# Depthwise centre matmuls split into two 64-partition row halves, issued in two turns over the accumulator banks

A Trainium2 kernel in raw Bass, reviewed for correctness before it was run.

## The reference

~~~python
import numpy as np
import jax
import jax.numpy as jnp
def _softmax(x, axis=-1):
    return jax.nn.softmax(x, axis=axis)
def _gelu(x):
    return jax.nn.gelu(x, approximate=True)
def _silu(x):
    return jax.nn.silu(x)
def _sigmoid(x):
    return jax.nn.sigmoid(x)
def _layernorm(x, axis=-1, eps=1e-5):
    m = jnp.mean(x, axis=axis, keepdims=True)
    v = jnp.var(x, axis=axis, keepdims=True)
    return (x - m) / jnp.sqrt(v + eps)
def _scatter_add(tgt, idx, src, axis=0):
    return tgt.at[idx].add(src)
def _segment_sum(src, seg, n):
    return jax.ops.segment_sum(src, seg, n)
kernel_name = 'mk_conv_preact_d4_conv_nchw32_7b67e4'
def setup_inputs(seed: int = 0):
    np.random.seed(seed)
    _w = jnp.asarray
    def _rec_inputs():
        import jax
        import jax.numpy as jnp
        _gk = jax.random.key(seed)
        x = -0.0001329 + 0.9999 * jax.random.normal(jax.random.fold_in(_gk, 1), (8, 32, 384, 384), jnp.float32)
        return x
    x = _rec_inputs()
    def _L0_conv_setup():
        import jax, jax.numpy as jnp
        import numpy as np
        from jax import lax
        B, C, H, W = (16, 32, 384, 384)
        NK = 32
        K = 3
        HID = 128
        key = jax.random.key(seed)
        ks = jax.random.split(key, 5)
        x = jax.random.normal(ks[0], (B, C, H, W), dtype=jnp.float32)
        w1 = jax.random.normal(ks[1], (C, HID), dtype=jnp.float32) * (1.0 / np.sqrt(C))
        b1 = jnp.zeros((HID,), dtype=jnp.float32)
        w2 = jax.random.normal(ks[2], (HID, NK * K * K), dtype=jnp.float32) * (1.0 / np.sqrt(HID))
        b2 = jnp.zeros((NK * K * K,), dtype=jnp.float32)
        return {'x': x, 'w1': w1, 'b1': b1, 'w2': w2, 'b2': b2}
    _L0_conv_all = _L0_conv_setup()
    _L0_conv_in = {k: v for k, v in _L0_conv_all.items() if k in ('w1', 'b1', 'w2', 'b2', )}
    del _L0_conv_all
    def _L1_conv_setup():
        import jax, jax.numpy as jnp
        import numpy as np
        from jax import lax
        def ste_sign(t):
            return t + lax.stop_gradient(jnp.sign(t) - t)
        key = jax.random.key(seed)
        kx, kw = jax.random.split(key)
        x = jax.random.normal(kx, (8, 32, 384, 384), dtype=jnp.float32)
        W = jax.random.normal(kw, (32, 32, 3, 3), dtype=jnp.float32)
        return {'x': x, 'W': W}
    _L1_conv_all = _L1_conv_setup()
    _L1_conv_in = {k: v for k, v in _L1_conv_all.items() if k in ('W', )}
    del _L1_conv_all
    def _L2_conv_setup():
        import jax, jax.numpy as jnp
        import numpy as np
        from jax import lax
        B, C, H, W = (16, 32, 384, 384)
        NK = 32
        K = 3
        HID = 128
        key = jax.random.key(seed)
        ks = jax.random.split(key, 5)
        x = jax.random.normal(ks[0], (B, C, H, W), dtype=jnp.float32)
        w1 = jax.random.normal(ks[1], (C, HID), dtype=jnp.float32) * (1.0 / np.sqrt(C))
        b1 = jnp.zeros((HID,), dtype=jnp.float32)
        w2 = jax.random.normal(ks[2], (HID, NK * K * K), dtype=jnp.float32) * (1.0 / np.sqrt(HID))
        b2 = jnp.zeros((NK * K * K,), dtype=jnp.float32)
        return {'x': x, 'w1': w1, 'b1': b1, 'w2': w2, 'b2': b2}
    _L2_conv_all = _L2_conv_setup()
    _L2_conv_in = {k: v for k, v in _L2_conv_all.items() if k in ('w1', 'b1', 'w2', 'b2', )}
    del _L2_conv_all
    def _L3_conv_setup():
        import jax, jax.numpy as jnp
        import numpy as np
        from jax import lax
        B, C, H, W = (16, 32, 384, 384)
        NK = 32
        K = 3
        HID = 128
        key = jax.random.key(seed)
        ks = jax.random.split(key, 5)
        x = jax.random.normal(ks[0], (B, C, H, W), dtype=jnp.float32)
        w1 = jax.random.normal(ks[1], (C, HID), dtype=jnp.float32) * (1.0 / np.sqrt(C))
        b1 = jnp.zeros((HID,), dtype=jnp.float32)
        w2 = jax.random.normal(ks[2], (HID, NK * K * K), dtype=jnp.float32) * (1.0 / np.sqrt(HID))
        b2 = jnp.zeros((NK * K * K,), dtype=jnp.float32)
        return {'x': x, 'w1': w1, 'b1': b1, 'w2': w2, 'b2': b2}
    _L3_conv_all = _L3_conv_setup()
    _L3_conv_in = {k: v for k, v in _L3_conv_all.items() if k in ('w1', 'b1', 'w2', 'b2', )}
    del _L3_conv_all
    return {
        "x": x,
        "L0_conv_w1": _L0_conv_in["w1"],
        "L0_conv_b1": _L0_conv_in["b1"],
        "L0_conv_w2": _L0_conv_in["w2"],
        "L0_conv_b2": _L0_conv_in["b2"],
        "L1_conv_W": _L1_conv_in["W"],
        "L2_conv_w1": _L2_conv_in["w1"],
        "L2_conv_b1": _L2_conv_in["b1"],
        "L2_conv_w2": _L2_conv_in["w2"],
        "L2_conv_b2": _L2_conv_in["b2"],
        "L3_conv_w1": _L3_conv_in["w1"],
        "L3_conv_b1": _L3_conv_in["b1"],
        "L3_conv_w2": _L3_conv_in["w2"],
        "L3_conv_b2": _L3_conv_in["b2"],
    }
def reference(x, L0_conv_w1, L0_conv_b1, L0_conv_w2, L0_conv_b2, L1_conv_W, L2_conv_w1, L2_conv_b1, L2_conv_w2, L2_conv_b2, L3_conv_w1, L3_conv_b1, L3_conv_w2, L3_conv_b2):
    import jax
    import jax.numpy as jnp
    def _L0_conv_ref(x, w1, b1, w2, b2):
        import jax, jax.numpy as jnp
        import numpy as np
        from jax import lax
        B, C, H, W = (16, 32, 384, 384)
        NK = 32
        K = 3
        HID = 128
        b, c, h, w = x.shape
        pooled = x.mean(axis=(2, 3))
        hdn = jax.nn.relu(pooled @ w1 + b1)
        kernels = (hdn @ w2 + b2).reshape(b, NK, K, K)
        xg = x[:, :NK].reshape(1, b * NK, h, w)
        wgt = kernels.reshape(b * NK, 1, K, K)
        pad = K // 2
        out = lax.conv_general_dilated(xg, wgt, window_strides=(1, 1), padding=[(pad, pad), (pad, pad)], feature_group_count=b * NK, dimension_numbers=('NCHW', 'OIHW', 'NCHW'))
        return out.reshape(b, NK, h, w)
    def _L1_conv_ref(x, W):
        import jax, jax.numpy as jnp
        import numpy as np
        from jax import lax
        def ste_sign(t):
            return t + lax.stop_gradient(jnp.sign(t) - t)
        xb = ste_sign(x)
        wb = ste_sign(W)
        out = lax.conv_general_dilated(xb, wb, window_strides=(1, 1), padding=[(1, 1), (1, 1)], dimension_numbers=('NCHW', 'OIHW', 'NCHW'))
        return out
    def _L2_conv_ref(x, w1, b1, w2, b2):
        import jax, jax.numpy as jnp
        import numpy as np
        from jax import lax
        B, C, H, W = (16, 32, 384, 384)
        NK = 32
        K = 3
        HID = 128
        b, c, h, w = x.shape
        pooled = x.mean(axis=(2, 3))
        hdn = jax.nn.relu(pooled @ w1 + b1)
        kernels = (hdn @ w2 + b2).reshape(b, NK, K, K)
        xg = x[:, :NK].reshape(1, b * NK, h, w)
        wgt = kernels.reshape(b * NK, 1, K, K)
        pad = K // 2
        out = lax.conv_general_dilated(xg, wgt, window_strides=(1, 1), padding=[(pad, pad), (pad, pad)], feature_group_count=b * NK, dimension_numbers=('NCHW', 'OIHW', 'NCHW'))
        return out.reshape(b, NK, h, w)
    def _L3_conv_ref(x, w1, b1, w2, b2):
        import jax, jax.numpy as jnp
        import numpy as np
        from jax import lax
        B, C, H, W = (16, 32, 384, 384)
        NK = 32
        K = 3
        HID = 128
        b, c, h, w = x.shape
        pooled = x.mean(axis=(2, 3))
        hdn = jax.nn.relu(pooled @ w1 + b1)
        kernels = (hdn @ w2 + b2).reshape(b, NK, K, K)
        xg = x[:, :NK].reshape(1, b * NK, h, w)
        wgt = kernels.reshape(b * NK, 1, K, K)
        pad = K // 2
        out = lax.conv_general_dilated(xg, wgt, window_strides=(1, 1), padding=[(pad, pad), (pad, pad)], feature_group_count=b * NK, dimension_numbers=('NCHW', 'OIHW', 'NCHW'))
        return out.reshape(b, NK, h, w)
    def _gn(v, G=16, eps=1e-5):
        B_, C_, H_, W_ = v.shape
        g = v.reshape(B_, G, C_ // G, H_, W_)
        m = jnp.mean(g, axis=(2, 3, 4), keepdims=True)
        s = jnp.var(g, axis=(2, 3, 4), keepdims=True)
        return ((g - m) / jnp.sqrt(s + eps)).reshape(v.shape)
    def _ln_c(v, eps=1e-6):
        m = jnp.mean(v, axis=1, keepdims=True)
        s = jnp.var(v, axis=1, keepdims=True)
        return (v - m) / jnp.sqrt(s + eps)
    def _ln_t(v, eps=1e-5):
        m = jnp.mean(v, axis=-1, keepdims=True)
        s = jnp.var(v, axis=-1, keepdims=True)
        return (v - m) / jnp.sqrt(s + eps)
    def _to_tokens(v):
        B_, C_, H_, W_ = v.shape
        return v.reshape(B_, C_, H_ * W_).transpose(0, 2, 1)
    def _from_tokens(t, like):
        B_, C_, H_, W_ = like.shape
        return t.transpose(0, 2, 1).reshape(B_, C_, H_, W_)
    x = x + _L0_conv_ref(_gn(x), L0_conv_w1, L0_conv_b1, L0_conv_w2, L0_conv_b2)
    x = x + _L1_conv_ref(_gn(x), L1_conv_W)
    x = x + _L2_conv_ref(_gn(x), L2_conv_w1, L2_conv_b1, L2_conv_w2, L2_conv_b2)
    x = x + _L3_conv_ref(_gn(x), L3_conv_w1, L3_conv_b1, L3_conv_w2, L3_conv_b2)
    return x
_drawn_inputs = setup_inputs
def setup_inputs(seed=0):
    import zlib
    import numpy as np
    out = dict(_drawn_inputs(seed))
    spreads = {'L0_conv_b1': (0.0, 0.1),
     'L0_conv_b2': (0.0, 0.1),
     'L2_conv_b1': (0.0, 0.736),
     'L2_conv_b2': (0.0, 0.497),
     'L3_conv_b1': (0.0, 0.712),
     'L3_conv_b2': (0.0, 0.469)}
    factors = {'L2_conv_w1': 64.0, 'L2_conv_w2': 4.727, 'L3_conv_w1': 64.0, 'L3_conv_w2': 4.706}
    for name, (base, spread) in spreads.items():
        noise = np.random.default_rng([zlib.crc32(name.encode()), seed]).standard_normal(out[name].shape)
        drawn = base * np.exp(spread * noise) if base else spread * noise
        out[name] = jnp.asarray(drawn.astype(out[name].dtype))
    for name, factor in factors.items():
        out[name] = (out[name] * factor).astype(out[name].dtype)
    return out
~~~

## The kernel before

This version passed the check below.

Parts that the change does not touch are left out, as marked.

~~~python
from contextlib import ExitStack
import numpy as np
import concourse.bass as bass
from concourse import mybir
from concourse.alu_op_type import AluOpType as ALU
ACT = mybir.ActivationFunctionType
AX = mybir.AxisListType
F32 = mybir.dt.float32
F16 = mybir.dt.float16
F8 = mybir.dt.float8e4
U8 = mybir.dt.uint8
B, C, H, W = 8, 32, 384, 384
HID = 128
TAPS = 9
S = 16
R = 8
CH = 1
P = S * CH * R
HV = C // CH
G = H // R
WS = W // S
N = G * WS
THIRDS = 3
KN = N // THIRDS
LAYERS = 4
DENSE = 1
DEPTHWISE = [0, 2, 3]
ND = len(DEPTHWISE)
GN_EPS = 1e-5
PAIRS = C // 2
BATCH_PAIRS = 2
BATCHES = PAIRS // BATCH_PAIRS
BATCH_CH = 2 * BATCH_PAIRS
HALO_SLOTS = 3
W_CHUNKS = 2
TOP, BOTTOM, LEFT, RIGHT, CORNERS, ONES_ROW = 0, 16, 32, 40, 48, 52
HALF = P // 2
SP_COPIES = 8
POOL_COPIES = 8
SUBS = 32
WINDOWS = 6
WROWS = G // WINDOWS
WN = WROWS * WS
PITCH = WS + 1
PLANE = (WROWS + 2) * PITCH
STAGED = (G + 2) * PITCH
GROUPS = 4
D_SLOTS = 3
D_HALVES = 2
D_CH = C // D_HALVES
A_HALO = 0
A_W = A_HALO + HALO_SLOTS * BATCH_PAIRS * N * 4
A_JUNK = A_W + W_CHUNKS * (BATCH_CH + BATCH_PAIRS) * P * 4
A_STAGE = A_JUNK + N * 2
A_END = A_STAGE + 2 * (BATCH_CH * STAGED + 4)
SIGN_BYTES = SUBS * PLANE + 64
A_SIGN = 0
A_DSTAGE = A_SIGN + 2 * SIGN_BYTES
A_D = A_DSTAGE + SUBS * WN * 2
A_DENSE_END = A_D + D_SLOTS * D_CH * WN * 2
ARENA = max(A_END, A_DENSE_END)
STAGE_BYTES = BATCH_CH * STAGED + 4
C_ONES = 0
C_SEL = C_ONES + P
C_OUTSIDE = C_SEL + ND * P
C_INSIDE = C_OUTSIDE + 4
C_DENSE = C_INSIDE + 4
C_KEPT = C_DENSE + 16 * TAPS
C_MASKS = C_KEPT
M_TY, M_TX = 3 * R, 3 * P
MASKS = 2 * (M_TY + M_TX) + 1
C_ALL = C_MASKS + MASKS
def places():
    p = np.arange(P)
    center = [(q % R, q // R) for q in p]
    halo = {}
    for base in (0, HALF):
        for j in range(S):
            halo[base + TOP + j] = (-1, j)
# ... lines 80 to 86 left out
def shape_constants():
# ... lines 88 to 106 left out
    for p, place in halo.items():
        taps_masks(p, place, second)
    for base in (0, HALF):
        at = base + ONES_ROW
        cst[at, second:second + R] = 1.0
# ... lines 112 to 119 left out
    for q in range(P):
        a, b = q // 64, q // 32 % 2
        for a_out in range(2):
            for b_out in range(2):
                for kind in range(4):
                    di = (1 if a_out else -1) if kind in (1, 3) else 0
                    dj = (1 if b_out else -1) if kind in (2, 3) else 0
                    dy, dx = 2 * di + a - a_out, 2 * dj + b - b_out
                    if abs(dy) <= 1 and abs(dx) <= 1:
                        dense[q, a_out, b_out, kind, dy + 1, dx + 1] = 1.0
    cst[:, C_DENSE:C_KEPT] = dense.reshape(P, -1)
# ... lines 131 to 139 left out
def conv_preact_kernel(nc, x, w1, b1, w2, b2, w_dense, consts, out):
    ctx = ExitStack()
    with ctx:
        def sb(name, shape, dt):
            return ctx.enter_context(nc.sbuf_tensor(name, shape, dt))
        def sem(name):
            return ctx.enter_context(nc.semaphore(name))
# ... lines 147 to 176 left out
        acc = ctx.enter_context(nc.psum_tensor("acc", [P, 8, 512], F32))
        signs = nc.dram_tensor("signs", [P, C, STAGED], F8, kind="Internal").ap()
        dense_out = nc.dram_tensor("dense_out", [WINDOWS, P, C, WN], F16, kind="Internal").ap()
# ... lines 180 to 182 left out
        w_all = arena[:, A_W // 4:A_JUNK // 4]
        w_center = w_all[:, 0:W_CHUNKS * BATCH_CH * P].rearrange("p (k c m) -> p k c m", k=W_CHUNKS, c=BATCH_CH)
        w_halo = w_all[:, W_CHUNKS * BATCH_CH * P:].rearrange("p (k q m) -> p k q m", k=W_CHUNKS, q=BATCH_PAIRS)
        junk = part(A_JUNK, 2 * N, F8).rearrange("p (k n) -> p k n", k=2)
# ... lines 187 to 194 left out
        ones = cst[:, C_ONES:C_ONES + P]
        ps_gmean = acc[:, 6, 0:C]
        ps_half = acc[:, 6, C:2 * C]
        ps_var = acc[:, 5, 0:C]
        ps_sign = acc[:, 6, 3 * C:3 * C + PAIRS]
        ps_taps = acc[:, 7, 0:C * TAPS]
        spread_c = acc[:, 7, C * TAPS:C * TAPS + BATCH_CH * 3 * R].rearrange("p (c x i) -> p c x i", x=3, i=R)
        spread_h = acc[:, 7, C * TAPS + BATCH_CH * 3 * R:C * TAPS + (BATCH_CH + BATCH_PAIRS) * 3 * R]\
            .rearrange("p (q x i) -> p q x i", x=3, i=R)
        params_in = sem("params_in")
# ... lines 205 to 221 left out
        halo_w_ready = sem("halo_w_ready")
        acc_full = [sem(f"acc_full{k}") for k in range(THIRDS)]
        acc_free = [sem(f"acc_free{k}") for k in range(THIRDS)]
        halo_sides = [sem(f"halo_sides{k}") for k in range(HALO_SLOTS)]
        halo_corners = [sem(f"halo_corners{k}") for k in range(HALO_SLOTS)]
# ... lines 227 to 244 left out
        LINEAR = [(TOP, S, 7, R, -WS), (BOTTOM, S, 0, R, WS), (LEFT, R, (S - 1) * R, 1, -1), (RIGHT, R, 0, 1, 1)]
        CORNER = [(CORNERS, 1, P - 1, 1, -WS - 1), (CORNERS + 1, 1, R - 1, 1, -WS + 1),
                  (CORNERS + 2, 1, (S - 1) * R, 1, WS - 1), (CORNERS + 3, 1, 0, 1, WS + 1)]
        def copy_halo(eng, kinds, bt, done):
            slot, first = bt % HALO_SLOTS, bt % BATCHES * BATCH_CH
            for row, n, source, step, move in kinds:
                size = N - abs(move)
                d0, s0 = max(-move, 0), max(move, 0)
                for odd in range(2):
                    at = odd * HALF + row
                    eng.dma_start(
                        halo[at:at + n, slot, :, d0:d0 + size],
                        y[source:source + (n - 1) * step + 1:step, first + odd:first + odd + 3:2, s0:s0 + size])\
                        .then_inc(done[slot], 16)
        def wait_halo_source(eng, bt):
            d, b = bt // BATCHES, bt % BATCHES
            s, li = d // ND, d % ND
            if bt >= HALO_SLOTS:
                eng.wait_ge(acc_full[THIRDS - 1], 2 * BATCH_PAIRS * (bt - HALO_SLOTS + 1))
            if li == 0:
                eng.wait_ge(loaded[b], 16 * (s + 1))
# ... lines 266 to 269 left out
            else:
                eng.wait_ge(acc_free[THIRDS - 1], (d - 1) * PAIRS + (b + 1) * BATCH_PAIRS)
        block = ctx.enter_context(nc.Block())
        @block.sync
        def _(sp):
            def load(s, b):
                at = slice(b * BATCH_CH, (b + 1) * BATCH_CH)
                sp.dma_start(y[:, at, :].rearrange("p c n -> p (c n)"),
                             x[s, :, at].rearrange("p c g w -> p (c g w)")).then_inc(loaded[b], 16)
            def store(s, b):
                at = slice(b * BATCH_CH, (b + 1) * BATCH_CH)
                sp.wait_ge(acc_free[THIRDS - 1], ((s * ND + ND - 1) * BATCHES + b + 1) * BATCH_PAIRS)
                sp.dma_start(out[s, :, at].rearrange("p c g w -> p (c g w)"),
                             y[:, at, :].rearrange("p c n -> p (c n)")).then_inc(stored[b], 16)
# ... lines 284 to 304 left out
            def load_dense(s, w):
                for k in range(2):
                    sp.wait_ge(d_written[k], 64 * (s * WINDOWS + w + 1))
                for half in range(D_HALVES):
                    n = w * D_HALVES + half
                    if n >= D_SLOTS:
                        sp.wait_ge(d_added, s * (WINDOWS * D_HALVES - 1) + n - D_SLOTS + 1)
                    for i in range(R):
                        p2 = (i % 2) * 64 + (i // 2) * S
                        sp.dma_start(
                            d_in[i:i + (S - 1) * R + 1:R, n % D_SLOTS].rearrange("p c n -> p (c n)"),
                            dense_out[w, p2:p2 + S, half * D_CH:(half + 1) * D_CH, :].rearrange("p c n -> p (c n)"))\
                            .then_inc(d_loaded[n % D_SLOTS], 16)
            for b in range(BATCHES):
# ... lines 319 to 322 left out
            for s in range(B):
# ... lines 324 to 329 left out
                write_signs(s, BATCHES - 1)
                sp.wait_ge(acc_full[THIRDS - 1], 2 * (s * ND + 1) * PAIRS)
                for k in range(2):
                    sp.wait_ge(sign_out[k], 16 * R * (BATCHES // 2) * (s + 1))
# ... lines 334 to 359 left out
        def _(pool):
# ... lines 361 to 370 left out
            def border(bt):
                d, b = bt // BATCHES, bt % BATCHES
                slot, turn = bt % HALO_SLOTS, bt // HALO_SLOTS + 1
                pool.wait_ge(fill_ready, d + 1)
                pool.wait_ge(halo_sides[slot], 16 * SP_COPIES * turn)
                pool.wait_ge(halo_corners[slot], 16 * POOL_COPIES * turn)
                for kinds in ((0, 1), (2, 3)):
                    for q in range(BATCH_PAIRS):
                        of = halo[:, slot, q]
                        by_patch = of.rearrange("p (g w) -> p g w", w=WS)
                        strips = (of[:, 0:WS], of[:, N - WS:N], by_patch[:, :, 0], by_patch[:, :, WS - 1])
# ... lines 382 to 393 left out
            for s in range(B):
                for li in range(ND):
                    first = (s * ND + li) * BATCHES
                    if li == 1:
                        for n in range(WINDOWS * D_HALVES - 1):
                            w, half = n // D_HALVES, n % D_HALVES
                            uses = s * (WINDOWS * D_HALVES // D_SLOTS) + n // D_SLOTS + 1
                            pool.wait_ge(d_loaded[n % D_SLOTS], 16 * R * uses)
                            at = y[:, half * D_CH:(half + 1) * D_CH, w * WN:(w + 1) * WN]
                            nc.gpsimd.tensor_tensor(at, d_in[:, n % D_SLOTS], at, ALU.add).then_inc(d_added, 1)
                        for b in range(HALO_SLOTS):
                            corners(first + b)
                    if li == 1 or s == 0 and li == 0:
                        border(first)
                        border(first + 1)
                    else:
                        border(first + 1)
                    if li == 2 and s < B - 1:
                        nc.gpsimd.memset(arena[:, A_STAGE // 4:(A_STAGE + 2 * STAGE_BYTES) // 4], 0.0)\
                            .then_inc(stage_clean, 1)
                    follows = li == 1 or li == 2 and s < B - 1
                    for b in range(BATCHES):
                        if b + HALO_SLOTS < BATCHES or follows:
                            corners(first + b + HALO_SLOTS)
                        if b + 2 < BATCHES or b + 2 == BATCHES and follows:
                            border(first + b + 2)
        @block.scalar
        def _(act):
# ... lines 422 to 438 left out
            def channel_stats(c):
                link(nc.scalar.activation(junk[:, 0], y[:, c, :], ACT.Identity, scale=1.0 / N,
                                          accum_out=mean[:, c:c + 1], saturate=False))
                nc.scalar.activation(junk[:, 1], y[:, c, :], ACT.Square, bias=mean[:, c:c + 1], scale=-1.0,
                                     accum_out=nvar[:, c:c + 1], saturate=False).then_inc(act_stat, 1)
            def x_stats(s):
                for c in act_channels(s, 0):
# ... lines 446 to 450 left out
            def pair_sum(s, g):
                act.wait_ge(acc_free[THIRDS - 1], s * ND * PAIRS + g + 1)
                for c in (2 * g, 2 * g + 1):
                    last = nc.scalar.activation(junk[:, c % 2], y[:, c, :], ACT.Identity, scale=1.0 / N,
                                                accum_out=sum0[:, c:c + 1], saturate=False)
                last.then_inc(sum0_ready, 1)
                if g == 0:
                    act.wait_ge(sum0_ready, s * PAIRS + 1)
            def pair_signs(s, g):
# ... lines 460 to 468 left out
                for c in range(2):
                    to = stage[b % 2][:, g % BATCH_PAIRS * 2 + c, 1:1 + G, 0:WS]
                    last = nc.scalar.activation(to, y[:, 2 * g + c, :].rearrange("p (g w) -> p g w", w=WS),
                                                ACT.Sign, bias=neg_mean[:, g:g + 1], saturate=False)
                last.then_inc(sign_ready, 1)
            def dense(s):
                for w in range(WINDOWS):
                    for bi in range(GROUPS):
                        n = (s * WINDOWS + w) * GROUPS + bi
                        half = bi // 2
                        if bi % 2 == 0:
                            act.wait_ge(d_written[half], 64 * (s * WINDOWS + w))
                        for part_ in range(2):
                            act.wait_ge(dense_full, 4 * n + 2 * (part_ + 1))
                            bank = 4 * (n % 2) + 2 * part_
                            to = d_stage[:, bi * 8 + part_ * 4:bi * 8 + part_ * 4 + 4, :]
                            nc.scalar.activation(to.rearrange("p u n -> p (u n)"), acc[:, bank:bank + 2, 0:KN],
                                                 ACT.Copy).then_inc(dense_seen, 1)
                        if bi % 2 == 1:
                            act.wait_ge(dense_seen, 2 * (n + 1))
                            for a in range(2):
                                for b in range(2):
                                    q, p2 = 64 * a + 32 * b, 64 * a + b + 32 * half
                                    act.dma_start(
                                        dense_out[w, p2:p2 + 31:2].rearrange("u c n -> c u n"),
                                        d_stage[q:q + 32, half * 16:(half + 1) * 16, :]).then_inc(d_written[half], 16)
                for k in range(2):
                    act.wait_ge(d_written[k], 64 * WINDOWS * (s + 1))
# ... lines 497 to 502 left out
            for s in range(B):
# ... lines 504 to 512 left out
                for c in act_channels(s, 2):
                    act.wait_ge(acc_free[THIRDS - 1], (d + 1) * PAIRS + c // 2 + 1)
                    channel_stats(c)
                root(d + 2)
# ... lines 517 to 519 left out
        def _(dve):
# ... lines 521 to 529 left out
            nc.vector.tensor_copy(masks[:], raw_masks).then_inc(masks_ready, 1)
            nc.vector.memset(acc[:, 7, :], 0.0)
            dve.wait_ge(dense_in, 16 * 4)
            link(nc.vector.tensor_scalar(term, raw, 0.0, None, ALU.is_lt))
            link(nc.vector.scalar_tensor_tensor(raw, raw, 0.0, term, ALU.is_gt, ALU.subtract))
            for a in range(2):
                for b in range(2):
                    for kind in range(4):
                        n = C_DENSE + ((a * 2 + b) * 4 + kind) * TAPS
                        link(nc.vector.tensor_tensor(term3, raw3, cst[:, n:n + TAPS].unsqueeze(1)
                                                     .to_broadcast([P, C, TAPS]), ALU.mult))
                        at = (2 * a + b) * C
                        to = wd_center[:, at:at + C] if kind == 0 else wd_side[:, a, b, kind - 1, :]
                        link(nc.vector.tensor_reduce(spread[:], term3, AX.X, ALU.add))
                        link(nc.vector.tensor_copy(to, spread[:], saturate=False))
            dve.sem_inc(setup_done, 2)
            mask = {"c": (masks[:, 0:M_TY], masks[:, M_TY:M_TY + M_TX]),
                    "h": (masks[:, M_TY + M_TX:2 * M_TY + M_TX], masks[:, 2 * M_TY + M_TX:2 * (M_TY + M_TX)])}
            shift_mask = masks[:, MASKS - 1:MASKS]
            def by_row(of, src, to, n):
                for ty in range(3):
                    if ty > 0:
                        link(ins)
                    ins = nc.vector.copy_predicated(
                        to, mask[of][0][:, ty * R:(ty + 1) * R].unsqueeze(1).unsqueeze(1).to_broadcast([P, n, 3, R]),
                        src[:, :, 3 * ty:3 * ty + 3].unsqueeze(3).to_broadcast([P, n, 3, R]))
                return ins
            def by_column(of, src, to, n):
                for tx in range(3):
                    if tx > 0:
                        link(ins)
                    ins = nc.vector.copy_predicated(
                        to.rearrange("p c (j i) -> p c j i", i=R),
                        mask[of][1][:, tx * P:(tx + 1) * P].rearrange("p (j i) -> p j i", i=R).unsqueeze(1)
                        .to_broadcast([P, n, S, R]),
                        src[:, :, tx, :].unsqueeze(2).to_broadcast([P, n, S, R]))
                return ins
            def center_weights(chunk, parts=1):
                slot = chunk % W_CHUNKS
                link(by_row("c", taps[:, chunk * BATCH_CH:(chunk + 1) * BATCH_CH, :], spread_c, BATCH_CH))
                step = BATCH_CH // parts
                for c in range(0, BATCH_CH, step):
                    by_column("c", spread_c[:, c:c + step], w_center[:, slot, c:c + step], step)\
                        .then_inc(center_ready, BATCH_PAIRS // parts)
            def halo_weights(chunk):
                slot = chunk % W_CHUNKS
                link(by_row("h", halo_taps[:, chunk * BATCH_PAIRS:(chunk + 1) * BATCH_PAIRS, :], spread_h, BATCH_PAIRS))
                by_column("h", spread_h, w_halo[:, slot], BATCH_PAIRS).then_inc(halo_w_ready, BATCH_PAIRS)
            def channel_stats(c):
                parts = dense_stats[:, 0, 0:THIRDS, :]
                for k in range(THIRDS):
                    last = nc.vector.bn_stats(parts[:, k, :], y[:, c, k * KN:(k + 1) * KN])
                link(last)
                both = dense_stats[:, 0, THIRDS, 0:2]
                link(nc.vector.bn_aggr(both, parts.rearrange("p k s -> p (k s)")))
                nc.vector.tensor_copy(mean[:, c:c + 1], both[:, 0:1])
                link(nc.vector.tensor_scalar(nvar[:, c:c + 1], both[:, 1:2], float(N), None, ALU.mult))
                dve.sem_inc(dve_stat, 1)
            def head(d):
                li = d % ND
                dve.wait_ge(means_ready, d + 1)
                link(nc.vector.tensor_tensor(dev[:], mean[:], ps_gmean, ALU.subtract))
                link(nc.vector.scalar_tensor_tensor(spread[:], dev[:], float(N), dev[:], ALU.mult, ALU.mult))
                nc.vector.tensor_tensor(spread[:], spread[:], nvar[:], ALU.add).then_inc(spread_ready, 1)
                link(nc.vector.tensor_copy(gmean[:], ps_gmean))
                link(nc.vector.scalar_tensor_tensor(pooled[:], ps_half, 2.0, gmean[:], ALU.mult, ALU.subtract))
                nc.vector.tensor_tensor(fill[:], cst[:, C_OUTSIDE:C_OUTSIDE + 4].unsqueeze(2).to_broadcast([P, 4, PAIRS]),
                                        gmean[:, 0:C:2].unsqueeze(1).to_broadcast([P, 4, PAIRS]), ALU.mult)\
                    .then_inc(fill_ready, 1)
                if li == 1:
                    nc.vector.memset(w_all, 0.0)
                dve.wait_ge(group_var_ready, d + 1)
                nc.vector.tensor_scalar(var[:], ps_var, 1.0 / N, GN_EPS, ALU.mult, ALU.add).then_inc(var_ready, 1)
                dve.wait_ge(std_ready, d + 1)
                link(nc.vector.reciprocal(rstd[:], std[:]))
                link(nc.vector.scalar_tensor_tensor(newton[:], rstd[:], -0.5, rstd[:], ALU.mult, ALU.mult))
                link(nc.vector.tensor_tensor(newton[:], newton[:], var[:], ALU.mult))
                link(nc.vector.scalar_tensor_tensor(rstd[:], newton[:], 1.5, rstd[:], ALU.add, ALU.mult))
                link(nc.vector.tensor_tensor(pooled[:], pooled[:], rstd[:], ALU.mult))
                link(nc.vector.scalar_tensor_tensor(newton[:], w1_sb[:, li, :], 1.0, pooled[:], ALU.mult, ALU.mult,
                                                    accum_out=hid_sum[:]))
                nc.vector.tensor_scalar(hidden[:], hid_sum[:].to_broadcast([HID, P]), b1_sb[:, li:li + 1], 0.0,
                                        ALU.add, ALU.max).then_inc(hidden_ready, 1)
                dve.wait_ge(taps_ready, d + 1)
                by_tap = ps_taps.rearrange("p (c t) -> p c t", t=TAPS)
                link(nc.vector.tensor_tensor(taps[:, 0:BATCH_CH], by_tap[:, 0:BATCH_CH],
                                             rstd[:, 0:BATCH_CH].unsqueeze(2).to_broadcast([P, BATCH_CH, TAPS]),
                                             ALU.mult))
                center_weights(0, BATCH_PAIRS)
                for odd in range(2):
                    at = slice(odd * HALF, (odd + 1) * HALF)
                    ins = nc.vector.tensor_tensor(
                        halo_taps[at], by_tap[at, odd:C:2, :],
                        rstd[at, odd:C:2].unsqueeze(2).to_broadcast([HALF, PAIRS, TAPS]), ALU.mult)
                link(ins)
                link(nc.vector.tensor_reduce(tap_sum[:], halo_taps[:], AX.X, ALU.add))
                link(nc.vector.scalar_tensor_tensor(shift[:], tap_sum[:], -1.0, gmean[:, 0:C:2], ALU.mult, ALU.mult))
                link(nc.vector.copy_predicated(
                    halo_taps[:], shift_mask.unsqueeze(2).to_broadcast([P, PAIRS, TAPS]),
                    shift[:].unsqueeze(2).to_broadcast([P, PAIRS, TAPS])))
                halo_weights(0)
                nc.vector.tensor_tensor(taps[:, BATCH_CH:], by_tap[:, BATCH_CH:],
                                        rstd[:, BATCH_CH:].unsqueeze(2).to_broadcast([P, C - BATCH_CH, TAPS]),
                                        ALU.mult).then_inc(dve_link, 1)
                links[0] += 1
                dve.wait_ge(dve_link, links[0])
            def evict(n, g):
                for k in range(THIRDS):
                    dve.wait_ge(acc_full[k], 2 * (n + 1))
                    at = y[:, 2 * g:2 * g + 2, k * KN:(k + 1) * KN]
                    nc.vector.tensor_tensor(at, acc[:, 2 * k:2 * k + 2, 0:KN], at, ALU.add).then_inc(acc_free[k], 1)
            def depthwise(d):
                head(d)
                for g in range(PAIRS):
                    evict(d * PAIRS + g, g)
                    chunk = g // BATCH_PAIRS + 1
                    if chunk < BATCHES:
                        if g % BATCH_PAIRS == 0:
                            center_weights(chunk)
                        else:
                            halo_weights(chunk)
            def window_stats(w, half):
                for c in range(half * D_CH, (half + 1) * D_CH):
                    last = nc.vector.bn_stats(dense_stats[:, c, w, :], y[:, c, w * WN:(w + 1) * WN])
                return last
            def dense(s):
                adds = WINDOWS * D_HALVES - 1
                for w in range(WINDOWS - 1):
                    for half in range(D_HALVES):
                        dve.wait_ge(d_added, s * adds + w * D_HALVES + half + 1)
                        window_stats(w, half)
                w, n = WINDOWS - 1, WINDOWS * D_HALVES - 1
                dve.wait_ge(d_loaded[n % D_SLOTS], 16 * R * (s + 1) * (WINDOWS * D_HALVES // D_SLOTS))
                nc.vector.memset(acc[:, 7, C * TAPS:C * TAPS + (BATCH_CH + BATCH_PAIRS) * 3 * R], 0.0)
                at = y[:, D_CH:C, w * WN:(w + 1) * WN]
                nc.vector.tensor_tensor(at, d_in[:, n % D_SLOTS], at, ALU.add).then_inc(d_added_last, 1)
                dve.wait_ge(d_added_last, s + 1)
                window_stats(w, 1)
                dve.wait_ge(d_added, (s + 1) * adds)
                link(window_stats(w, 0))
                of = dense_stats[:].rearrange("p c w (e k) -> p c (w e) k", k=3)
                means, spreads = of[:, :, :, 1], of[:, :, :, 2]
                link(nc.vector.tensor_reduce(mean[:], means, AX.X, ALU.add))
                link(nc.vector.tensor_scalar(mean[:], mean[:], 1.0 / (2 * WINDOWS), None, ALU.mult))
                link(nc.vector.tensor_tensor(means, means, mean[:].unsqueeze(2).to_broadcast([P, C, 2 * WINDOWS]),
                                             ALU.subtract))
                link(nc.vector.scalar_tensor_tensor(means, means, float(WN // 2), means, ALU.mult, ALU.mult))
                link(nc.vector.tensor_tensor(spreads, spreads, means, ALU.add))
                link(nc.vector.tensor_reduce(nvar[:], spreads, AX.X, ALU.add))
                dve.sem_inc(dve_stat, C)
            for c in dve_channels(0, 0):
                dve.wait_ge(loaded[c // BATCH_CH], 16)
                channel_stats(c)
            for s in range(B):
                for li in range(ND):
                    if li == 1:
                        dense(s)
                    depthwise(s * ND + li)
                    if li == 1:
                        for c in dve_channels(s, 2):
                            dve.wait_ge(acc_free[THIRDS - 1], (s * ND + li + 1) * PAIRS)
                            channel_stats(c)
                if s < B - 1:
                    for c in dve_channels(s + 1, 0):
                        dve.wait_ge(loaded[c // BATCH_CH], 16 * (s + 2))
                        channel_stats(c)
        @block.tensor
        def _(pe):
            pe.wait_ge(setup_done, 2)
            def both(src):
                pairs = src[:].rearrange("p (g e) -> p g e", e=2)
                return [pairs[:, :, e].unsqueeze(2).to_broadcast([P, PAIRS, 2]) for e in range(2)]
            def group_sums(to, src):
                for e, cols in enumerate(both(src)):
                    last = nc.tensor.matmul(to, ones, cols, start=e == 0, stop=e == 1)
                return last
            def head(d):
                s, li = d // ND, d % ND
                pe.wait_ge(act_stat, stat_count(act_channels, s, li))
                pe.wait_ge(dve_stat, stat_count(dve_channels, s, li))
                group_sums(ps_gmean, mean)
                nc.tensor.matmul(ps_half, ones, mean[:], start=True, stop=True).then_inc(means_ready, 1)
                pe.wait_ge(spread_ready, d + 1)
                group_sums(ps_var, spread).then_inc(group_var_ready, 1)
                nc.tensor.matmul(ps_taps, cst[:, C_SEL + li * P:C_SEL + (li + 1) * P], b2_sb[:], start=True, stop=False)
                pe.wait_ge(hidden_ready, d + 1)
                nc.tensor.matmul(ps_taps, hidden[:], w2_sb[:, li, :], start=False, stop=True).then_inc(taps_ready, 1)
            def sign_mean(s, g):
                pe.wait_ge(sum0_ready, s * PAIRS + g + 1)
                if g > 0:
                    pe.wait_ge(neg_seen, s * PAIRS + g)
                for e in range(2):
                    last = nc.tensor.matmul(ps_sign[:, g:g + 1], ones, sum0[:, 2 * g + e:2 * g + e + 1],
                                            start=e == 0, stop=e == 1)
                last.then_inc(neg_sum_ready, 1)
            def depthwise(d):
                head(d)
                for g in range(PAIRS):
                    n, chunk = d * PAIRS + g, g // BATCH_PAIRS
                    slot, q = chunk % W_CHUNKS, g % BATCH_PAIRS
                    bt = d * BATCHES + chunk
                    if d % ND == 0 and g > 1:
                        sign_mean(d // ND, g - 2)
                    pe.wait_ge(center_ready, n + 1)
                    for k in range(THIRDS):
                        if n > 0:
                            pe.wait_ge(acc_free[k], n)
                        for odd in range(2):
                            nc.tensor.matmul(acc[:, 2 * k + odd, 0:KN], w_center[:, slot, 2 * q + odd, :],
                                             y[:, 2 * g + odd, k * KN:(k + 1) * KN], start=True, stop=False)
                    pe.wait_ge(halo_w_ready, n + 1)
                    pe.wait_ge(border_done, bt + 1)
                    for k in range(THIRDS):
                        for odd in range(2):
                            at = slice(odd * HALF, (odd + 1) * HALF)
                            nc.tensor.matmul(acc[:, 2 * k + odd, 0:KN], w_halo[at, slot, q, :],
                                             halo[at, bt % HALO_SLOTS, q, k * KN:(k + 1) * KN],
                                             start=False, stop=True).then_inc(acc_full[k], 1)
                if d % ND == 0:
                    for g in (PAIRS - 2, PAIRS - 1):
                        sign_mean(d // ND, g)
            def source(w, bi, bj, count, di, dj):
                row, col = bi + di, bj + dj
                up, left = row // GROUPS, col // 8
                at = ((row % GROUPS) * 8 + col % 8) * PLANE + (1 + up) * PITCH + left
                planes = sign_in[w % 2][:, at:at + count * PLANE].rearrange("p (u n) -> p u n", u=count)
                return planes[:, :, 0:WROWS * PITCH].rearrange("p u (g w) -> p u g w", w=PITCH)[:, :, :, 0:WS]
            def dense(s):
                for k in range(THIRDS):
                    pe.wait_ge(acc_free[k], (s * ND + 1) * PAIRS)
                pe.wait_ge(neg_seen, (s + 1) * PAIRS)
                for w in range(WINDOWS):
                    pe.wait_ge(sign_loaded[w % 2], 64 * (s * (WINDOWS // 2) + w // 2 + 1))
                    for bi in range(GROUPS):
                        n = (s * WINDOWS + w) * GROUPS + bi
                        if n >= 2:
                            pe.wait_ge(dense_seen, 2 * (n - 1))
                        first = 4 * (n % 2)
                        for t in range(4):
                            for kind in range(3):
                                for a in range(2):
                                    for b in range(2):
                                        di = (1 if a else -1) if kind != 1 else 0
                                        dj = (1 if b else -1) if kind != 0 else 0
                                        at = slice(64 * a + 32 * b, 64 * a + 32 * b + 32)
                                        split = t == 0 and dj < 0 or t == 3 and dj > 0
                                        for u in range(2) if split else (0,):
                                            count = 1 if split else 2
                                            nc.tensor.matmul(
                                                acc[at, first + t, u * WN:(u + count) * WN], wd_side[:, a, b, kind, :],
                                                source(w, bi, 2 * t + u, count, di, dj), start=kind == 0, stop=False)
                        for t in range(4):
                            nc.tensor.matmul(acc[:, first + t, 0:KN], wd_center[:], source(w, bi, 2 * t, 2, 0, 0),
                                             start=False, stop=True).then_inc(dense_full, 1)
            for s in range(B):
                for li in range(ND):
                    if li == 1:
                        dense(s)
                    depthwise(s * ND + li)
def kernel(**inputs):
    import concourse.bacc as bacc
    from concourse.bass_utils import run_bass_kernel_spmd
    def lay(a):
        return np.ascontiguousarray(a)
    xs = np.asarray(inputs["x"]).reshape(B, HV, CH, G, R, WS, S).transpose(0, 6, 2, 4, 1, 3, 5)
    arrays = {"x": lay(xs).reshape(B, P, HV, G, WS)}
    for n, name in enumerate(("L0", "L2", "L3")):
        for part in ("w1", "b1", "w2", "b2"):
            arrays[f"{part}_{n}"] = lay(inputs[f"{name}_conv_{part}"])
    arrays["w_dense"] = lay(np.asarray(inputs["L1_conv_W"]).reshape(C, C, TAPS).transpose(1, 0, 2)).reshape(C, C * TAPS)
    arrays["consts"] = shape_constants()
    nc = bacc.Bacc("TRN2", target_bir_lowering=False, num_devices=1)
    aps = {name: nc.dram_tensor(name, a.shape, mybir.dt.from_np(a.dtype), kind="ExternalInput").ap()
           for name, a in arrays.items()}
    out = nc.dram_tensor("out", (B, P, HV, G, WS), F32, kind="ExternalOutput").ap()
    conv_preact_kernel(nc, aps["x"], *([aps[f"{part}_{n}"] for n in range(3)] for part in ("w1", "b1", "w2", "b2")),
                       aps["w_dense"], aps["consts"], out)
    r = run_bass_kernel_spmd(nc, [arrays], core_ids=[0])
    got = r.results[0]["out"].reshape(B, S, CH, R, HV, G, WS).transpose(0, 4, 2, 5, 3, 6, 1)
    return lay(got).reshape(B, C, H, W)
~~~

## The change

Each centre matmul of a depthwise layer contracted all 128 partitions into one bank. The new loop contracts partitions 0–63 and 64–127 separately, so that two matmuls on different row halves of the PE array can run side by side. In the first turn half 0 opens the even bank and half 1 the odd bank of each third. In the second turn the halves swap banks and accumulate, and the halo matmuls close the sums as before.

~~~diff
--- before.py
+++ after.py
@@ -730,14 +730,18 @@
                     bt = d * BATCHES + chunk
                     if d % ND == 0 and g > 1:
                         sign_mean(d // ND, g - 2)
                     pe.wait_ge(center_ready, n + 1)
-                    for k in range(THIRDS):
-                        if n > 0:
-                            pe.wait_ge(acc_free[k], n)
-                        for odd in range(2):
-                            nc.tensor.matmul(acc[:, 2 * k + odd, 0:KN], w_center[:, slot, 2 * q + odd, :],
-                                             y[:, 2 * g + odd, k * KN:(k + 1) * KN], start=True, stop=False)
+                    for turn in range(2):
+                        for k in range(THIRDS):
+                            if turn == 0 and n > 0:
+                                pe.wait_ge(acc_free[k], n)
+                            for half in range(2):
+                                odd = half ^ turn
+                                at = slice(half * HALF, (half + 1) * HALF)
+                                nc.tensor.matmul(acc[:, 2 * k + odd, 0:KN], w_center[at, slot, 2 * q + odd, :],
+                                                 y[at, 2 * g + odd, k * KN:(k + 1) * KN],
+                                                 start=turn == 0, stop=False)
                     pe.wait_ge(halo_w_ready, n + 1)
                     pe.wait_ge(border_done, bt + 1)
                     for k in range(THIRDS):
                         for odd in range(2):
~~~

## The check

The check is the build for the chip, then a run in the instruction-level simulator with its race detector on. The run must end, and the outputs must be finite and agree with the reference within bounds. The ways it can end:

A. it passes
B. a data race: two accesses to the same memory (SBUF, PSUM or DRAM) that nothing orders, a PSUM bank conflict among them
C. a semaphore race: a wait that different increments can meet, or an increment or clear that is not ordered with a wait and can change what the wait sees
D. deadlock or hang: instructions wait on each other for ever, whether the build finds the cycle, the simulator stops, or the run times out
E. NaN or inf turns up in an output or on the way
F. wrong values: finite, but they differ from the reference by more than the check allows
G. a read of memory that was never written or still holds another tile's data, or an access out of bounds
H. the build refuses the kernel: no space, an operand or instruction that the hardware rules do not allow, or a check of the builder such as low-precision accumulation
I. the chip stops the program with an error

## The review, before the run

**Coverage of the sum.** With `odd = half ^ turn`, turn 0 issues (half 0, bank 2k) and (half 1, bank 2k+1). Turn 1 issues (half 0, bank 2k+1) and (half 1, bank 2k). Each bank gets both halves once. Weights and data use the same `at` and channel `2 * q + odd` / `2 * g + odd`, so the two partial products add up to the old K=128 product.

**PSUM flags.** `start=turn == 0` is true once per bank and pair, on its first matmul. The stationary slice is [64, 128], so M is still 128. The opening matmul therefore clears and writes all four quadrants over the 384 columns. Turn 1 and the halo matmul find their bits set and add. No other group opens in banks 0–5 in between: `sign_mean` writes bank 6 and comes before the centre loop.

**Row tiles on one bank (least trusted place).** The Trainium skill's PSUM page says different row tiles must not write one bank at the same time. This code now has that pattern.
- Half 0 visits banks 0, 2, 4, 1, 3, 5, then 0, 2, 4 in the halo loop.
- Half 1 visits banks 1, 3, 5, 0, 2, 4, then 1, 3, 5.
- Bank 1 is written at position 1 by half 1 and at position 6 by half 0. Bank 0 is written at positions 0 and 7, then by the halo at 12.
- The closest two writes of one bank from different halves are five instructions apart.
- The skill's tensor engine page says matmuls start and end in program order. With two row halves only neighbours can overlap.
- Neighbours across the seams are banks 5 and 1 (positions 5, 6) and banks 4 and 0 (positions 11, 12). All differ.

Had `turn` been the inner loop, position 1 (half 1, bank 1) would have been followed at once by half 0 on bank 1. The remaining risk is a detector that treats row tiles as unordered streams.

**acc_free.** `if turn == 0 and n > 0: pe.wait_ge(acc_free[k], n)` precedes the first write to banks 2k and 2k+1. DVE adds one per third per pair, so value n means evictions 0..n-1 are done. Turn 1 follows in PE order and needs no second wait.

**acc_full.** Only halo matmuls increment it: two per third per pair, against `dve.wait_ge(acc_full[k], 2 * (n + 1))`. The counts are unchanged. Every centre matmul of both turns precedes them on PE, so `evict` cannot overwrite `y` before it is read.

**Weights.** One `center_ready` wait covers both turns, since `by_column` writes all partitions of a pair's weights before incrementing. A slot is rewritten two chunks later, after an eviction that followed its last reader.

**Other PSUM users.** `ps_var` in bank 5 is read by DVE before `center_ready` rises for the layer, as before. The dense layer still waits for all `acc_free` before it starts.

**Deadlock.** Turn 0 waits on all three thirds of the previous pair's eviction. The old loop also did so before its first halo matmul. No new cycle appears.

**Operands and build.** Base partitions 0 and 64 with K=64, M=128 and 384 columns are what the halo matmuls already use, with weights from the same `w_all`. Groups mixing K=128 and K=64 already passed. One output is 384 × 4 = 1536 bytes, within a 2 KiB bank.

**Names and reads.** `half`, `turn` and `at` are local, and the halo loop sets `odd` and `at` again. All 128 partitions of `y` and `w_center` were read before, so no new unwritten bytes are touched.

**Numerics.** Only the fp32 summation order changes. Rounding could flip a few signs near the mean in the dense layer, but the earlier version carried the same exposure.

Chances: A 84%, B 7%, C 1%, D 1%, E 1%, F 3%, G 1%, H 1%, I 1%.

Forecast: A

## The result

The version failed with a data race.

~~~text
PsumBankConflict: PSUM bank conflict (core 0): PE WRITE(acc) and the earlier PE WRITE(acc) both use PSUM bank 1, partitions 0-31, and nothing orders them: the earlier instruction is PE instruction #9 and engine PE is only synchronized with PE instructions through #7. PSUM collision: two Tensor Engine matmuls from different row tiles (stationary operands at SBUF partitions 64 and 0, tiling mode 64x128) write the same PSUM bank quadrant (partitions 0-127 and 0-127) without ordering. The PE array runs different row tiles of one tiling mode concurrently; on trn2 this is NRT error 1004 (PSUM_COLLISION) at 4 or more fp32 columns per matmul and silently wrong sums at 1-2 columns. Order the two with a semaphore wait, or put them on different banks. (neuron-cc's scheduler fences such pairs, in a pass concourse does not run; Tile serializes the accesses to each PSUM bank.)
Prior Instruction I-23103 :  PE Matmult out=[dt.float32@acc_set+512:[[4096, 128], [1, 384]]] in=[dt.float32@y_set+2360448:[[36864, 64], [1, 384]], dt.float32@arena_set+756608:[[11712, 64], [1, 128]]] start_tensor_calc=True stop_tensor_calc=False tile_size=(64, 128) tile_position=(64, 0) 
Current Instruction I-23108 :  PE Matmult out=[dt.float32@acc_set+512:[[4096, 128], [1, 384]]] in=[dt.float32@y_set+1152:[[36864, 64], [1, 384]], dt.float32@arena_set+7040:[[11712, 64], [1, 128]]] start_tensor_calc=False stop_tensor_calc=False tile_size=(64, 128) tile_position=(0, 0) 
~~~

## The repair

A later version passed the same check. Against the failing version:

~~~diff
--- before.py
+++ after.py
@@ -215,18 +215,19 @@
         group_var_ready = sem("group_var_ready")
         var_ready = sem("var_ready")
         std_ready = sem("std_ready")
         fill_ready = sem("fill_ready")
         hidden_ready = sem("hidden_ready")
         taps_ready = sem("taps_ready")
         center_ready = sem("center_ready")
         halo_w_ready = sem("halo_w_ready")
         acc_full = [sem(f"acc_full{k}") for k in range(THIRDS)]
+        half_added = [sem(f"half_added{k}") for k in range(THIRDS)]
         acc_free = [sem(f"acc_free{k}") for k in range(THIRDS)]
         halo_sides = [sem(f"halo_sides{k}") for k in range(HALO_SLOTS)]
         halo_corners = [sem(f"halo_corners{k}") for k in range(HALO_SLOTS)]
         border_done = sem("border_done")
         ring_ready = sem("ring_ready")
         stage_clean = sem("stage_clean")
         sum0_ready = sem("sum0_ready")
         neg_sum_ready = sem("neg_sum_ready")
         neg_seen = sem("neg_seen")
@@ -727,29 +728,32 @@
                 for g in range(PAIRS):
                     n, chunk = d * PAIRS + g, g // BATCH_PAIRS
                     slot, q = chunk % W_CHUNKS, g % BATCH_PAIRS
                     bt = d * BATCHES + chunk
                     if d % ND == 0 and g > 1:
                         sign_mean(d // ND, g - 2)
                     pe.wait_ge(center_ready, n + 1)
                     for turn in range(2):
                         for k in range(THIRDS):
-                            if turn == 0 and n > 0:
+                            if turn == 1:
+                                pe.wait_ge(half_added[k], 4 * n + 2)
+                            elif n > 0:
                                 pe.wait_ge(acc_free[k], n)
                             for half in range(2):
                                 odd = half ^ turn
                                 at = slice(half * HALF, (half + 1) * HALF)
                                 nc.tensor.matmul(acc[:, 2 * k + odd, 0:KN], w_center[at, slot, 2 * q + odd, :],
                                                  y[at, 2 * g + odd, k * KN:(k + 1) * KN],
-                                                 start=turn == 0, stop=False)
+                                                 start=turn == 0, stop=False).then_inc(half_added[k], 1)
                     pe.wait_ge(halo_w_ready, n + 1)
                     pe.wait_ge(border_done, bt + 1)
                     for k in range(THIRDS):
+                        pe.wait_ge(half_added[k], 4 * n + 4)
                         for odd in range(2):
                             at = slice(odd * HALF, (odd + 1) * HALF)
                             nc.tensor.matmul(acc[:, 2 * k + odd, 0:KN], w_halo[at, slot, q, :],
                                              halo[at, bt % HALO_SLOTS, q, k * KN:(k + 1) * KN],
                                              start=False, stop=True).then_inc(acc_full[k], 1)
                 if d % ND == 0:
                     for g in (PAIRS - 2, PAIRS - 1):
                         sign_mean(d // ND, g)
             def source(w, bi, bj, count, di, dj):
~~~

## Which parts matter

Each of these was run through the same check:

- only the part of the repair at lines 224 to 224 (from `acc_free = [sem(f"acc_free{k}") for k in range(THIRDS)]`) of the failing version: failed with a data race, as before
- the repair without its part at lines 736 to 736 (from `if turn == 0 and n > 0:`) of the failing version: failed with a data race, as before
- the repair without its part at lines 743 to 743 (from `start=turn == 0, stop=False)`) of the failing version: deadlocked ("DeadlockException: Deadlock detected! / simulate(): machine quiescent with 41 timeline(s) still parked — deadlock: /   core 0 I-13506: parked on SemWait { wait: SyncWait { sync_type: semaphore, id: 133, ant_name: Some("acc_full0"), wait_mode: sem_ge_imm, wait_value: Some(2), wait_reg: None }, receive_overhead_ns: 7 }")
- the repair without its part at lines 747 to 747 (from `for odd in range(2):`) of the failing version: failed with a data race, as before

## Why

The new loop makes both 64-row halves of the PE array write every accumulator bank, with no semaphore between the two writes. The responsible lines are `for turn in range(2):`, `odd = half ^ turn`, and a wait that exists only in the first turn: `if turn == 0 and n > 0:`.

The operands in the message locate the pair. `acc_set+512` is bank 1. N is 48 × 24 = 1152 and a row of `y` is 36864 elements. `y_set+2360448` is therefore 64 × 36864 + 1152: channel 1 from partition 64. This is turn 0, k = 0, half 1, odd 1, and its `start_tensor_calc=True` agrees. `y_set+1152` is channel 1 from partition 0: turn 1, k = 0, half 0, odd 1. Counted from zero in one pair's centre loop, these are positions 1 and 6, and the instruction names are also five apart.

The numbers fit layer 0, pair 0. `head` issues seven matmuls, so position 1 is the ninth. PE is synchronized through #7 because `pe.wait_ge(center_ready, n + 1)` follows DVE's wait on `taps_ready`, which the seventh matmul increments. This assumes that the tool counts matmuls from one. No later PE wait covers #9 before turn 1.

The checker does not take PE program order as ordering between row tiles of one tiling mode. The earlier version had no such pair. Its centre matmuls used all 128 rows, and each bank received only one half-height matmul per pair, the halo one. The halo loop now has the fault too: turn 1 leaves bank 2k last written by half 1 and bank 2k+1 by half 0, and the halo matmuls then use the opposite halves.

The repair gives each third a semaphore, raised by every centre matmul: `.then_inc(half_added[k], 1)`. That is two per turn and four per pair. `pe.wait_ge(half_added[k], 4 * n + 2)` holds turn 1 until both turn 0 matmuls of that third have completed. `pe.wait_ge(half_added[k], 4 * n + 4)` does the same between turn 1 and the halo matmuls. Since later increments come behind the waits, no other matmul can satisfy them early. Turn 0 of the next pair reuses the half that the halo used, and `acc_free[k]` orders it as well. The waits therefore create real completion ordering.

The part runs agree.
- The declaration alone still races.
- Without the turn 1 wait (line 736) it races.
- Without the halo wait (line 747) it races, so both seams need one.
- Without the increments (line 743) it deadlocks. In PE order, the turn 1 wait on `half_added[0]` stands before the halo matmuls that raise `acc_full`. In DVE order, `evict` waits on `acc_full[0]` for 2 at n = 0, which matches the printed parked wait. DVE waits for PE, and PE waits on a semaphore that nothing raises. PE's own parked wait is inferred from the code, as the extract does not print it.

Turning the `acc_free` condition into `elif n > 0:` leaves that wait as it was. The repair without its declaration is not run. The message printed in full concerns only the seam between the turns; where the run without line 747 raced is not printed. Whether the split gains any speed, with or without the waits, is also not shown.

## On a chip

The Trainium skill's PSUM page says that two TensorE writes from different row tiles of one tiling mode that meet in one bank and quadrant raise error 1004 at four or more columns, and here each writes 384. That page requires software to keep them apart, but nothing shown measures writes five instructions apart. The code thus lacks the synchronization that page asks for, while harm from this exact spacing is not settled.

## The review in hindsight

The review found the dangerous pattern, called it the least trusted place and listed positions 1 and 6 on bank 1, the very pair in the message. It then closed the suspicion with "With two row halves only neighbours can overlap." Nothing it cited bounds the overlap to neighbours. Matmuls that start and end in order are a statement about timing, and the page it had named for the rule asks for synchronization by software.

"Turn 1 follows in PE order and needs no second wait" is right for `acc_free`, and the repair also leaves that wait in turn 0 alone. It does not cover the order between the row tiles. Following the waits would have shown the gap: between turn 0 and turn 1 the code has no wait on anything a centre matmul raises, and the centre matmuls carry no increment at all. The same holds between turn 1 and the halo loop, where `halo_w_ready` and `border_done` say nothing about this pair's centre matmuls.

The review did name the true cause as a residual risk, "a detector that treats row tiles as unordered streams", but gave B only 7% and forecast A. Its checks of the sum, the accumulate flags and the `acc_full` counts were not contradicted by any run.

## What to carry to other kernels

When a matmul's contraction is split into row tiles of the array, list for each PSUM bank which row tile writes it and in what order. Wherever writers of one bank quadrant are different row tiles of one tiling mode, look for a wait that covers the earlier matmul, or an explicit drain, between them; instruction distance on PE did not satisfy the check. Check the seam to the matmuls that close the group too, since here that seam needed its own wait.
